# A change to a kernel

A Trainium2 kernel in raw Bass. Each change is traced through the code before it is run; then its result is given, and at the end why.

## The inputs

From the reference program:

~~~python
kernel_name = 'mk_xattn_ffn_d1_seqx_r8_cd3f0d'
~~~

The reference program's inputs, by name, type and shape:

~~~text
x: float32 [4, 256, 256]
itok_BxS_13_99985: int32 [4, 256]
ctx_2048: float32 [4, 256, 256]
L0_ffn_router_weight: float32 [16, 256]
L0_ffn_e_bias: float32 [16]
L0_ffn_w_up: float32 [16, 256, 128]
L0_ffn_w_down: float32 [16, 128, 256]
L0_ffn_shared_up: float32 [256, 512]
L0_ffn_shared_down: float32 [512, 256]
~~~

## The kernel

This version passes the check below. Parts that the changes do not touch are left out, as marked.

~~~python
import concourse.bass as bass
from concourse import mybir
from contextlib import ExitStack
F32, F32R, BF16, I32 = mybir.dt.float32, mybir.dt.float32r, mybir.dt.bfloat16, mybir.dt.int32
ALU, ACT = mybir.AluOpType, mybir.ActivationFunctionType
AXX = mybir.AxisListType.X
P = 128
TOKENS, D = 1024, 256
KB = D // P
NT = TOKENS // P
CHUNKS, CT = 2, 4
CW = CT * P
E1, F1, VOCAB = 4, 256, 12500
PER_EXPERT = VOCAB // E1
E2, F2, K2 = 16, 128, 2
GROUPS, GE = 4, 4
SH = 512
SB = SH // P
EPS = 1e-5
# ... lines 20 to 26 stand in the diff
NG = 8
FIRST = 5
# ... lines 29 to 31 left out
def build(nc, x, token_ids, ctx_w, router_w, e_bias, w_up, w_down, shared_up, shared_down, out):
    ctx = ExitStack()
    with ctx:
        def sb(name, shape, dt=F32):
            return ctx.enter_context(nc.sbuf_tensor(name, shape, dt))
        def sem(name):
            return ctx.enter_context(nc.semaphore(name))
        slots = nc.dram_tensor("slots", [SLOT_TILES * P, ROW], F32, kind="Internal").ap()
        routed = nc.dram_tensor("routed", [K2 * TOKENS, D], F32, kind="Internal").ap()
        X = sb("X", [P, NT, D])
        rows = sb("rows", [P, NT * K2 * ROW])
        rows_v = rows[:, :].rearrange("p (t k r) -> p t k r", t=NT, k=K2)
        back = rows[:, 0:NT * K2 * D].rearrange("p (t r) -> p t r", t=NT)
        XThi = sb("XThi", [P, KB, TOKENS], F32R)
        XTlo = sb("XTlo", [P, KB, TOKENS], F32R)
# ... lines 47 to 55 stand in the diff
        SUlo = sb("SUlo", [P, KB, SH], F32R)
        sd_raw = sb("sd_raw", [P, SB, D])
        SDhi = sb("SDhi", [P, SB, D], F32R)
        SDlo = sb("SDlo", [P, SB, D], F32R)
        WU = sb("WU", [P, E2 * KB * F2])
        WD = sb("WD", [P, E2 * D])
        ids = sb("ids", [P, TOKENS], I32)
        code = sb("code", [P, TOKENS], BF16)
        sg = sb("sg", [P, 4, CW])
        sq = sb("sq", [P, 4, CW])
        act1 = sb("act1", [P, 4, CW])
# ... lines 67 to 73 stand in the diff
        shift = sb("shift", [P, NT])
        var = sb("var", [P, NT])
# ... lines 76 to 86 left out
        ident = sb("ident", [P, P])
        before = sb("before", [P, P], BF16)
        ones = sb("ones", [P, P], BF16)
        lower_group = sb("lower_group", [P, GROUPS, GROUPS])
        expert_no = sb("expert_no", [P, E2])
# ... lines 92 to 94 left out
        ones_f = sb("ones_f", [P, E2])
        SC = sb("SC", [P, NT, E2])
        biased = sb("biased", [P, NT, E2])
        def over_ids(at, words):
            return ids[:, at:at + words].bitcast(F32)
        pairs = over_ids(0, 192).rearrange("p (n s) -> p n s", s=6)
        gscore = sb("gscore", [P, NT, GROUPS])
        beats = over_ids(192, 128).rearrange("p (t g o) -> p t g o", g=GROUPS, o=GROUPS)
        ties = over_ids(320, 128).rearrange("p (t g o) -> p t g o", g=GROUPS, o=GROUPS)
        grank = sb("grank", [P, NT, GROUPS])
        masked = sb("masked", [P, NT, E2])
        top = sb("top", [P, NT, 8])
        top_i = sb("top_i", [P, NT, 8], mybir.dt.uint32)
        cand = over_ids(448, 256).rearrange("p (k t e) -> p k t e", k=K2, t=NT)
        hit = sb("hit", [P, K2, NT, E2])
        chosen = sb("chosen", [P, NT, E2], BF16)
        pv = sb("pv", [P, K2, NT])
        psum_w = sb("psum_w", [P, NT])
        over = over_ids(704, 128).rearrange("p (e t) -> p e t", e=E2)
# ... lines 114 to 119 stand in the diff
        past = yTs[0:1, 0, :].rearrange("p (n e) -> p n e", e=E2)
        texp = sb("texp", [1, 32])
        texp_i = sb("texp_i", [1, 32], I32)
        misc = [ctx.enter_context(nc.psum_tensor(f"misc{i}", [P, CW], F32)) for i in range(2)]
        H = [ctx.enter_context(nc.psum_tensor(f"H{i}", [P, CW], F32)) for i in range(4)]
        YT = [ctx.enter_context(nc.psum_tensor(f"YT{i}", [P, CW], F32)) for i in range(2)]
        W_BANKS = [H[2], H[3], YT[0], YT[1]]
        x_in = [sem(f"x_in{c}") for c in range(CHUNKS)]
        ids_in, ctx_in, rw_in, bias_in = sem("ids_in"), [sem(f"ctx_in{h}") for h in range(2)], sem("rw_in"), sem("bias_in")
        su_in, sd_in, wu_in, wd_in = sem("su_in"), sem("sd_in"), sem("wu_in"), sem("wd_in")
        pads_out = sem("pads_out")
        consts = sem("consts")
        dve_chain = sem("dve_chain")
        normed = sem("normed")
        moved = sem("moved")
        hi_done = sem("hi_done")
        misc_free = sem("misc_free")
        w_moved = sem("w_moved")
        whi_done = sem("whi_done")
        wlo_done = sem("wlo_done")
        shi_done = sem("shi_done")
# ... lines 141 to 147 stand in the diff
        ghi_done, glo_done = sem("ghi_done"), sem("glo_done")
        y_done = sem("y_done")
        yT_saved = sem("yT_saved")
        scored = sem("scored")
        chosen_ready = sem("chosen_ready")
        spots_ready = sem("spots_ready")
        weighed = sem("weighed")
# ... lines 155 to 167 left out
        out_ready = sem("out_ready")
        out_done = sem("out_done")
# ... lines 170 to 179 stand in the diff
        slots_t = slots.rearrange("(n p) r -> n p r", p=P)
        block = ctx.enter_context(nc.Block())
        @block.sync
        def _(sp):
            for c in range(CHUNKS):
                sp.dma_start(X[:, c * CT:(c + 1) * CT, :], x_t[:, c * CT:(c + 1) * CT, :]).then_inc(x_in[c], 16)
# ... lines 186 to 191 left out
            sp.wait_ge(rows_out, 16 * K2 * NT)
# ... lines 193 to 208 left out
            for q in range(4):
                sp.wait_ge(out_ready, q + 1)
                sp.dma_start(out_t[:, 2 * q:2 * q + 2, :], X[:, 2 * q:2 * q + 2, :]).then_inc(out_done, 16)
# ... lines 212 to 214 left out
        def _(pool):
            n = [0]
# ... lines 217 to 223 stand in the diff
            const(pool.memset(pad_row[:], 0.0))
            const(pool.memset(ones[:], 1.0))
            const(pool.memset(ones_f[:], 1.0))
            pool.wait_ge(consts, n[0])
            const(pool.affine_select(out=ident[:], in_=ident[:], compare_op=ALU.not_equal, fill=1.0, base=0,
# ... lines 229 to 243 left out
            for k, (raw, hi, lo, landed) in enumerate(((su_raw, SUhi, SUlo, su_in), (sd_raw, SDhi, SDlo, sd_in))):
                pool.wait_ge(landed, 16)
                pool.tensor_copy(hi[:], raw[:]).then_inc(shi_done, 1)
                pool.wait_ge(shi_done, k + 1)
                pool.tensor_tensor(lo[:], raw[:], hi[:].bitcast(F32), ALU.subtract).then_inc(slo_done, 1)
            pool.wait_ge(consts, CONSTS)
            pool.wait_ge(wu_in, 16)
            pool.wait_ge(wd_in, 16)
            pool.dma_start(slots.rearrange("(n p) r -> p n r", p=P),
                           pad_row[:].unsqueeze(1).broadcast_to([P, SLOT_TILES, ROW])).then_inc(pads_out, 16)
            for t in range(NT):
# ... lines 255 to 264 stand in the diff
                        rows_v[:, t, k, :], None, bounds_check=SLOT_TILES * P - 1,
                        oob_is_err=False).then_inc(rows_out, 16)
            def scatter(b, n):
                pool.wait_ge(y_saved, n + 1)
                pool.wait_ge(dest_ready, n + 1)
                pool.sem_inc(scatters_begun, 1)
                pool.indirect_dma_start(
                    routed, bass.IndirectOffsetOnAxis(ap=dest[:, b:b + 1], axis=0),
                    Y[:, b, :], None, bounds_check=K2 * TOKENS - 1, oob_is_err=False).then_inc(y_out[b], 16)
# ... lines 274 to 276 left out
            for n_ in range(SLOT_TILES // NXS * NXS, SLOT_TILES):
                scatter(n_ % NXS, n_)
# ... lines 279 to 287 stand in the diff
                for j in range(CT):
                    last = pe.transpose(bank[:, j * P:(j + 1) * P],
                                        rows_v[:, c * CT + j, 0, kb * P:(kb + 1) * P], ident[:])
                last.then_inc(moved, 1)
            def transpose_w(e):
                for kb in range(KB):
                    for ib in range(KB):
                        last = pe.transpose(W_BANKS[e][:, kb * F1 + ib * P:kb * F1 + (ib + 1) * P],
                                            ctx_raw[:, e * KB + ib, kb * P:(kb + 1) * P], ident[:])
                last.then_inc(w_moved, 1)
            def split_product(dst, pairs_of, sg_check=False):
                terms = [t for (ahi, alo, bhi, blo) in pairs_of for t in ((ahi, bhi), (ahi, blo), (alo, bhi))]
                for j, (a, b) in enumerate(terms):
                    last = pe.matmul(dst, a, b, start=(j == 0), stop=(j == len(terms) - 1))
                return last
            def hidden(s):
                c, e = divmod(s, E1)
                if e == 0:
                    for kb in range(KB):
                        u = SPLITS.index(U_X[c][kb]) + 1
                        pe.wait_ge(hi_done, u)
                        pe.wait_ge(misc_free, U_X[c][kb] + 1)
                pe.wait_ge(whi_done, e + 1)
                pe.wait_ge(wlo_done, e + 1)
                for b in range(2):
                    n = 2 * s + b
                    if n >= 4:
                        pe.wait_ge(sq_done, n - 3)
                    w = slice(b * P, (b + 1) * P)
                    cw = slice(c * CW, (c + 1) * CW)
                    split_product(H[n % 4][:], [(WThi[:, e, kb, w], WTlo[:, e, kb, w],
                                                 XThi[:, kb, cw], XTlo[:, kb, cw]) for kb in range(KB)]
                                  ).then_inc(h_ready, 1)
            def project(s):
                c, e = divmod(s, E1)
                if e == 0:
                    if c:
                        pe.wait_ge(yT_saved, 2 * c)
                    else:
                        pe.wait_ge(wlo_done, E1)
                for b in range(2):
# ... lines 329 to 331 left out
                    for db in range(KB):
                        w = slice(db * P, (db + 1) * P)
                        g = n % NG
                        terms = ((WThi, Ghi), (WThi, Glo), (WTlo, Ghi))
                        for j, (a, gg) in enumerate(terms):
                            last = pe.matmul(YT[db][:], a[:, e, b, w], gg[:, g, :],
                                             start=(e == 0 and b == 0 and j == 0),
                                             stop=(e == E1 - 1 and b == 1 and j == 2))
                last.then_inc(y_done, 1)
            def transpose_back(c):
                for half in range(2):
                    bank = use(U_BACK[c][half])
                    pe.wait_ge(yT_saved, 2 * c + 2)
                    for j in range(2):
                        for db in range(KB):
                            t = 2 * half + j
                            last = pe.transpose(bank[:, j * D + db * P:j * D + (db + 1) * P],
# ... lines 349 to 368 stand in the diff
                    pe.wait_ge(slo_done, 1)
                    pe.wait_ge(sq_done, n - 3)
                    w = slice(ib * P, (ib + 1) * P)
                    cw = slice(c * CW, (c + 1) * CW)
                    split_product(H[n % 4][:], [(SUhi[:, kb, w], SUlo[:, kb, w],
                                                 XThi[:, kb, cw], XTlo[:, kb, cw]) for kb in range(KB)]
# ... lines 375 to 381 stand in the diff
                    t = c * CT + j
                    if t >= 2:
                        pe.wait_ge(sd_added, t - 1)
                    tw = slice(j * P, (j + 1) * P)
                    g = [(NBLK + SB * c + ib) % NG for ib in range(SB)]
                    split_product(YT[t % 2][:, 0:D], [(Ghi[:, g[ib], tw], Glo[:, g[ib], tw],
                                                       SDhi[:, ib, :], SDlo[:, ib, :]) for ib in range(SB)]
                                  ).then_inc(sd_ready, 1)
            pe.wait_ge(consts, CONSTS)
            for e in range(2):
                pe.wait_ge(ctx_in[0], 16)
                transpose_w(e)
            for kb in range(KB):
                transpose_x(0, kb, U_X[0][kb], normed, CT)
            for e in range(2, E1):
                pe.wait_ge(ctx_in[1], 16)
# ... lines 398 to 413 stand in the diff
            hidden(5)
            project(3)
            hidden(6)
            transpose_back(0)
            project(4)
            hidden(7)
            project(5)
            project(6)
            project(7)
# ... lines 423 to 438 stand in the diff
            pe.matmul(ranks, before[:], chosen[:].rearrange("p t e -> p (t e)"), start=True, stop=False)
            for t in range(NT - 1):
                pe.matmul(bank[:, (t + 1) * E2:NT * E2].rearrange("p (t e) -> p t e", e=E2), ones[:],
                          chosen[:, t:t + 1, :].broadcast_to([P, NT - 1 - t, E2]),
                          start=False, stop=(t == NT - 2))
            for t in range(NT):
# ... lines 445 to 451 stand in the diff
                n = base + k
                pe.wait_ge(xs_in[k % NXS], NXS * n + (16 - NXS * (k % NXS)))
                if not (isinstance(base, int) and n < 2):
                    pe.wait_ge(xt_saved, n - 1)
                for kb in range(KB):
                    last = pe.transpose(misc[k % 2][:, kb * P:(kb + 1) * P],
                                        XS[:, k % NXS, kb * P:(kb + 1) * P], ident[:])
                last.then_inc(xt_ready, 1)
            def slot_up(base, k):
# ... lines 461 to 465 left out
                for kb in range(KB):
                    last = pe.matmul(H[k % 2][:, 0:P], WU_now[:, k % 2, kb * F2:(kb + 1) * F2],
                                     XST[:, k % 2, kb * P:(kb + 1) * P], start=(kb == 0), stop=(kb == KB - 1))
                last.then_inc(up_ready, 1)
# ... lines 470 to 477 left out
            pe.wait_ge(misc_free, U_RANK + 1)
            pe.wait_ge(sd_added, NT)
            pe.wait_ge(sq_done, NBLK + CHUNKS * SB)
# ... lines 481 to 498 left out
        def _(act):
            for h in range(2):
                act.dma_start(ctx_raw[:, h * E1:(h + 1) * E1, :],
                              ctx_w.rearrange("e (b p) d -> p (e b) d", p=P)[:, h * E1:(h + 1) * E1, :]
# ... lines 503 to 518 stand in the diff
            def take(n, func):
                act.wait_ge(h_ready, n + 1)
                if n >= 4:
                    act.wait_ge(act_ready, n - 3)
                i = nc.scalar.activation(sg[:, n % 4, :], H[n % 4][:], func)
                if func == ACT.Relu:
                    i.then_inc(sq_done, 1)
                    return
                nc.scalar.activation(sq[:, n % 4, :], H[n % 4][:], ACT.Square).then_inc(sq_done, 1)
            def act_hi(n):
# ... lines 529 to 531 left out
                nc.scalar.activation(Ghi[:, n % NG, :], act1[:, n % 4, :], ACT.Copy).then_inc(ghi_done, 1)
# ... lines 533 to 538 left out
            def save_y(c):
                act.wait_ge(y_done, E1 * (c + 1))
                if c:
                    act.wait_ge(moved, U_BACK[c - 1][1] + 1)
                for db in range(KB):
                    nc.scalar.activation(yTs[:, db, :], YT[db][:], ACT.Copy).then_inc(yT_saved, 1)
            def apply_norm(call, tiles=CT):
                c = call % CHUNKS
                act.wait_ge(stats_ready, call + 1)
                for t in range(c * CT, c * CT + tiles):
                    nc.scalar.activation(rows_v[:, t, 0, 0:D], X[:, t, :], ACT.Identity, bias=shift[:, t:t + 1],
                                         scale=rstd[:, t:t + 1]).then_inc(normed, 1)
            def w_hi(e):
# ... lines 552 to 561 stand in the diff
            apply_norm(0, 2)
            x_hi(0, U_X[0])
# ... lines 564 to 566 left out
            apply_norm(1)
            hi_step(0)
            take_step(1)
            x_hi(1, U_X[1])
            hi_step(1)
# ... lines 572 to 578 stand in the diff
            hi_step(4)
# ... lines 580 to 582 left out
            hi_step(6)
# ... lines 584 to 598 stand in the diff
                take(NBLK + SB + ib, ACT.Relu)
            for ib in range(SB):
                act_hi(NBLK + SB + ib)
            def slot_save_x(base, k):
# ... lines 603 to 606 left out
                nc.scalar.activation(XST[:, k % 2, :], misc[k % 2][:, 0:D], ACT.Copy).then_inc(xt_saved, 1)
            def slot_relu(base, k):
# ... lines 609 to 612 left out
                nc.scalar.activation(R[:, k % 2, :], H[k % 2][:, 0:P], ACT.Relu).then_inc(r_ready, 1)
            def slot_save_y(base, k):
# ... lines 615 to 619 left out
                nc.scalar.activation(Y[:, k % NXS, :], YT[k % 2][:, 0:D], ACT.Copy,
                                     scale=meta[:, bass.ds(2 * n, 1)].bitcast(F32)).then_inc(y_saved, 1)
# ... lines 622 to 639 left out
        def _(dve):
            chain = [0]
# ... lines 642 to 647 stand in the diff
                then(ins)
                settle()
            V = nc.vector
# ... lines 651 to 665 stand in the diff
                link(V.tensor_scalar(var[:, cs], mv[:, cs, 1], EPS, None, ALU.add))
                link(V.tensor_scalar(guess[:, cs], var[:, cs].bitcast(I32), 1, None, ALU.arith_shift_right))
                link(V.tensor_scalar(y.bitcast(I32), guess[:, cs], -1.0, float(0x5F3759DF), ALU.mult, ALU.add))
                for _ in range(3):
                    link(V.tensor_tensor(var[:, cs], y, y, ALU.mult))
                    link(V.tensor_tensor(var[:, cs], var[:, cs], minus_half_var[:, cs], ALU.mult))
                    link(V.scalar_tensor_tensor(out=y, in0=var[:, cs], scalar=1.5, in1=y, op0=ALU.add, op1=ALU.mult))
                V.scalar_tensor_tensor(out=shift[:, cs], in0=mv[:, cs, 0], scalar=-1.0, in1=y, op0=ALU.mult,
                                       op1=ALU.mult).then_inc(stats_ready, 1)
            def w_lo(e):
                dve.wait_ge(whi_done, e + 1)
                V.tensor_tensor(WTlo[:, e], W_BANKS[e][:].rearrange("p (k n) -> p k n", k=KB),
# ... lines 678 to 699 stand in the diff
                    dve.wait_ge(y_done, (n - NG) // 2 + 1)
                V.tensor_tensor(Glo[:, n % NG, :], act1[:, n % 4, :], Ghi[:, n % NG, :].bitcast(F32),
                                ALU.subtract).then_inc(glo_done, 1)
            def act_step(s):
                c, e = divmod(s, E1)
                cw = slice(c * CW, (c + 1) * CW)
# ... lines 706 to 711 left out
                for b in range(2):
# ... lines 713 to 716 left out
                    V.tensor_tensor(act1[:, n % 4, :], sg[:, n % 4, :], sq[:, n % 4, :],
                                    ALU.mult).then_inc(act_ready, 1)
# ... lines 719 to 721 left out
            def shared_act(n):
                dve.wait_ge(sq_done, n + 1)
                dve.wait_ge(ghi_done, n - 3)
                dve.wait_ge(glo_done, n - 3)
                V.tensor_tensor(act1[:, n % 4, :], sg[:, n % 4, :], sg[:, n % 4, :], ALU.mult).then_inc(act_ready, 1)
            def add_back(c):
                for half in range(2):
                    u = U_BACK[c][half]
                    t = c * CT + 2 * half
                    dve.wait_ge(moved, u + 1)
# ... lines 732 to 814 stand in the diff
            act_step(1)
            x_lo(1, U_X[1])
            lo_step(1)
            encode(1)
# ... lines 819 to 825 stand in the diff
            lo_step(4)
            add_back(0)
# ... lines 828 to 872 stand in the diff
            V.tensor_scalar(texp_i[:], texp[:], float(E2 - 1), None, ALU.min).then_inc(texp_ready, 1)
# ... lines 874 to 881 stand in the diff
                shared_act(n)
            for n in range(NBLK + SB, NBLK + 2 * SB):
                act_lo(n)
            for t in range(CT):
# ... lines 886 to 893 left out
            def slot_act(base, k):
# ... lines 895 to 898 left out
                V.tensor_tensor(AT[:, k % 2, :], R[:, k % 2, :], R[:, k % 2, :], ALU.mult).then_inc(a_ready, 1)
# ... lines 900 to 909 left out
            def pick_up(base, k, e):
# ... lines 911 to 913 left out
                V.tensor_copy(WU_now[:, k % 2, :], WU[:, bass.ds(e * (KB * F2), KB * F2)]).then_inc(up_picked, 1)
            def pick_down(base, k, e):
# ... lines 916 to 918 left out
                V.tensor_copy(WD_now[:, k % 2, :], WD[:, bass.ds(e * D, D)]).then_inc(down_picked, 1)
# ... lines 920 to 952 left out
            for q in range(4):
# ... lines 954 to 956 left out
                V.tensor_tensor(X[:, tw, :], X[:, tw, :], back[:, tw, D:2 * D], ALU.add).then_inc(out_ready, 1)
# ... lines 958 to 974 left out
~~~

## The check

Each version is built for the chip and then run in the instruction-level simulator with its race detector on. The run must end, and the outputs must be finite and agree with the reference within bounds. A version can fail by a data race, a semaphore race, a deadlock, NaN or inf, wrong values, a read of memory that it has not written, or a refusal by the build. The simulator fills memory that was never written with NaN and refuses most reads of bytes that still belong to an earlier tile.

## Change 1, to the kernel above

~~~diff
--- before.py
+++ after.py
@@ -20,7 +20,7 @@
 ROW = D + 2
 SLOT_TILES = (K2 * TOKENS - E2) // P + E2
 OUT_OF_BOUNDS = 4096
-CONSTS = 15
+CONSTS = 14
 NXS = 4
 STEPS = CHUNKS * E1
 NBLK = 2 * STEPS
@@ -47,9 +47,8 @@
         ctx_raw = sb("ctx_raw", [P, E1 * KB, D])
         WThi = sb("WThi", [P, E1, KB, F1], F32R)
         WTlo = sb("WTlo", [P, E1, KB, F1], F32R)
-        rw_raw = sb("rw_raw", [P, D])
-        RWhi = sb("RWhi", [P, KB, P], F32R)
-        RWlo = sb("RWlo", [P, KB, P], F32R)
+        rw_raw = sb("rw_raw", [E2, D])
+        RWT = sb("RWT", [P, KB, E2])
         bias = sb("bias", [P, E2])
         su_raw = sb("su_raw", [P, KB, SH])
         SUhi = sb("SUhi", [P, KB, SH], F32R)
@@ -67,7 +66,6 @@
         Ghi = sb("Ghi", [P, NG, CW], F32R)
         Glo = sb("Glo", [P, NG, CW], F32R)
         yTs = sb("yTs", [P, KB, CW])
-        logits_T = sb("logits_T", [E2, CW])[:]
         stats = sb("stats", [P, NT, 6])
         mv = sb("mv", [P, NT, 2])
         rstd = sb("rstd", [P, NT])
@@ -114,6 +112,7 @@
         tiles_of = sb("tiles_of", [P, E2])
         tiles_to = sb("tiles_to", [P, E2])
         first = sb("first", [P, E2])
+        picked = sb("picked", [P, K2, NT, E2])
         place = over_ids(832, 128).rearrange("p (t e) -> p t e", e=E2)
         spot = sb("spot", [P, K2, NT])
         spot_i = sb("spot_i", [P, K2, NT], I32)
@@ -141,7 +140,6 @@
         slo_done = sem("slo_done")
         stats_ready = sem("stats_ready")
         copied = sem("copied")
-        logits_saved = sem("logits_saved")
         h_ready = sem("h_ready")
         sq_done = sem("sq_done")
         act_ready = sem("act_ready")
@@ -170,10 +168,12 @@
         U_X = [[0, 1], [2, 3]]
         U_RW = 4
         U_BACK = [[5, 6], [7, 8]]
-        U_X2 = [[9, 10], [13, 14]]
-        U_LOGITS = [[11, 12], [15, 16]]
-        U_RANK = 17
-        SPLITS = [0, 1, 2, 3, 4, 9, 10, 13, 14]
+        U_X2 = [[9, 10], [11, 12]]
+        U_LOGITS = 13
+        U_RANK = 14
+        SPLITS = [0, 1, 2, 3, 9, 10, 11, 12]
+        def bank_of(u):
+            return YT[U_X2[1].index(u)] if u in U_X2[1] else misc[u % 2]
         x_t = x.rearrange("b (s p) d -> p (b s) d", p=P)
         out_t = out.rearrange("b (s p) d -> p (b s) d", p=P)
         routed_t = routed.rearrange("(t p k) d -> p t (k d)", p=P, k=K2)
@@ -217,7 +217,6 @@
             def const(ins):
                 n[0] += 1
                 ins.then_inc(consts, 1)
-            const(pool.memset(rw_raw[:], 0.0))
             const(pool.memset(ident[:], 0.0))
             const(pool.memset(before[:], 1.0))
             const(pool.memset(lower_group[:], 1.0))
@@ -255,10 +254,10 @@
                 pool.wait_ge(normed, NT + (t // CT + 1) * CT)
                 pool.tensor_copy(rows_v[:, t, 1, 0:D], rows_v[:, t, 0, 0:D]).then_inc(copied, 1)
             pool.wait_ge(pads_out, 16)
+            pool.wait_ge(weighed, 1)
             pool.wait_ge(spots_ready, 1)
             pool.wait_ge(copied, NT)
             for t in range(NT):
-                pool.wait_ge(weighed, t // CT + 1)
                 for k in range(K2):
                     pool.indirect_dma_start(
                         slots, bass.IndirectOffsetOnAxis(ap=spot_i[:, k, t:t + 1], axis=0),
@@ -279,9 +278,12 @@
         @block.tensor
         def _(pe):
             def use(u):
-                if u >= 2:
-                    pe.wait_ge(misc_free, u - 1)
-                return misc[u % 2]
+                if u in U_X2[1]:
+                    pe.wait_ge(yT_saved, 2 * CHUNKS)
+                elif u >= 2:
+                    before_it = u - 2 if u < U_LOGITS else u - 4
+                    pe.wait_ge(misc_free, before_it + 1)
+                return bank_of(u)
             def transpose_x(c, kb, u, reader_sem, value):
                 bank = use(u)
                 pe.wait_ge(reader_sem, value)
@@ -349,20 +351,18 @@
                                                 yTs[:, db, t * P:(t + 1) * P], ident[:])
                     last.then_inc(moved, 1)
             def route(c):
-                bank = use(U_LOGITS[c][0])
-                for u in (U_X2[c][1], U_RW):
-                    pe.wait_ge(hi_done, SPLITS.index(u) + 1)
-                    pe.wait_ge(misc_free, u + 1)
-                cw = slice(c * CW, (c + 1) * CW)
-                split_product(bank[:], [(RWhi[:, kb, :], RWlo[:, kb, :], XThi[:, kb, cw], XTlo[:, kb, cw])
-                                        for kb in range(KB)]).then_inc(moved, 1)
-            def route_back(c):
-                bank = use(U_LOGITS[c][1])
-                pe.wait_ge(logits_saved, c + 1)
-                for j in range(CT):
-                    last = pe.transpose(bank[:, j * E2:(j + 1) * E2], logits_T[:, j * P:(j + 1) * P],
-                                        ident[0:E2, 0:E2])
-                last.then_inc(moved, 1)
+                bank = use(U_LOGITS)
+                pe.wait_ge(misc_free, U_RW + 1)
+                pe.wait_ge(hi_done, SPLITS.index(U_X2[c][1]) + 1)
+                pe.wait_ge(misc_free, U_X2[c][1] + 1)
+                for t in range(c * CT, (c + 1) * CT):
+                    tw = slice(t * P, (t + 1) * P)
+                    terms = [(part, kb) for part in (XThi, XTlo) for kb in range(KB)]
+                    for j, (part, kb) in enumerate(terms):
+                        last = pe.matmul(bank[:, t * E2:(t + 1) * E2], part[:, kb, tw].bitcast(F32), RWT[:, kb, :],
+                                         start=(j == 0), stop=(j == len(terms) - 1))
+                if c == CHUNKS - 1:
+                    last.then_inc(moved, 1)
             def shared_up_blocks(c, blocks):
                 for ib in blocks:
                     n = NBLK + SB * c + ib
@@ -375,7 +375,7 @@
                                   ).then_inc(h_ready, 1)
             def shared_down_tiles(c):
                 pe.wait_ge(slo_done, 2)
-                pe.wait_ge(yT_saved, 2 * CHUNKS)
+                pe.wait_ge(misc_free, U_X2[1][1] + 1)
                 pe.wait_ge(ghi_done, NBLK + SB * (c + 1))
                 pe.wait_ge(glo_done, NBLK + SB * (c + 1))
                 for j in range(CT):
@@ -398,16 +398,17 @@
                 transpose_w(e)
             hidden(0)
             hidden(1)
+            hidden(2)
             for kb in range(KB):
                 transpose_x(1, kb, U_X[1][kb], normed, 2 * CT)
-            hidden(2)
             project(0)
             hidden(3)
             project(1)
             bank = use(U_RW)
             pe.wait_ge(rw_in, 16)
             for kb in range(KB):
-                last = pe.transpose(bank[:, kb * P:(kb + 1) * P], rw_raw[:, kb * P:(kb + 1) * P], ident[:])
+                last = pe.transpose(bank[:, kb * E2:(kb + 1) * E2], rw_raw[:, kb * P:(kb + 1) * P],
+                                    ident[0:E2, 0:E2])
             last.then_inc(moved, 1)
             hidden(4)
             project(2)
@@ -423,16 +424,11 @@
             transpose_back(1)
             for kb in range(KB):
                 transpose_x(0, kb, U_X2[0][kb], normed, 3 * CT)
-            route(0)
-            route_back(0)
-            shared_up_blocks(0, (0, 1))
             for kb in range(KB):
                 transpose_x(1, kb, U_X2[1][kb], normed, 4 * CT)
-            shared_up_blocks(0, (2,))
+            route(0)
             route(1)
-            shared_up_blocks(0, (3,))
-            route_back(1)
-            shared_up_blocks(1, (0, 1))
+            shared_up_blocks(0, (0, 1, 2))
             bank = use(U_RANK)
             pe.wait_ge(chosen_ready, CHUNKS)
             ranks = bank[:, 0:NT * E2]
@@ -445,7 +441,8 @@
                 last = pe.matmul(bank[:, NT * E2:(NT + 1) * E2], ones[:], chosen[:, t, :],
                                  start=(t == 0), stop=(t == NT - 1))
             last.then_inc(moved, 1)
-            shared_up_blocks(1, (2, 3))
+            shared_up_blocks(0, (3,))
+            shared_up_blocks(1, range(SB))
             shared_down_tiles(0)
             shared_down_tiles(1)
             def slot_transpose(base, k):
@@ -503,16 +500,12 @@
                               ).then_inc(ctx_in[h], 16)
             act.dma_start(ids[:], token_ids.rearrange("(o b) s -> o (b s)", o=1).broadcast_to([P, TOKENS])
                           ).then_inc(ids_in, 16)
-            act.wait_ge(consts, 1)
-            act.dma_start(rw_raw[0:E2, :], router_w).then_inc(rw_in, 16)
+            act.dma_start(rw_raw[:], router_w).then_inc(rw_in, 16)
             act.dma_start(bias[:], e_bias.rearrange("(o e) -> o e", o=1).broadcast_to([P, E2])
                           ).then_inc(bias_in, 16)
             def split_hi(u, dst):
                 act.wait_ge(moved, u + 1)
-                src = misc[u % 2][:]
-                if len(dst.shape) == 3:
-                    src = misc[u % 2][:, 0:dst.shape[1] * dst.shape[2]].rearrange("p (k n) -> p k n", k=dst.shape[1])
-                nc.scalar.activation(dst, src, ACT.Copy).then_inc(hi_done, 1)
+                nc.scalar.activation(dst, bank_of(u)[:], ACT.Copy).then_inc(hi_done, 1)
             def x_hi(c, uses):
                 for kb in range(KB):
                     split_hi(uses[kb], XThi[:, kb, c * CW:(c + 1) * CW])
@@ -552,10 +545,9 @@
                 act.wait_ge(w_moved, e + 1)
                 nc.scalar.activation(WThi[:, e], W_BANKS[e][:].rearrange("p (k n) -> p k n", k=KB),
                                      ACT.Copy).then_inc(whi_done, 1)
-            def scores(c):
-                act.wait_ge(moved, U_LOGITS[c][1] + 1)
-                nc.scalar.activation(SC[:, c * CT:(c + 1) * CT, :],
-                                     misc[U_LOGITS[c][1] % 2][:, 0:CT * E2].rearrange("p (t e) -> p t e", e=E2),
+            def scores():
+                act.wait_ge(moved, U_LOGITS + 1)
+                nc.scalar.activation(SC[:], bank_of(U_LOGITS)[:, 0:NT * E2].rearrange("p (t e) -> p t e", e=E2),
                                      ACT.Sigmoid).then_inc(scored, 1)
             w_hi(0)
             w_hi(1)
@@ -572,7 +564,6 @@
             take_step(2)
             hi_step(2)
             take_step(3)
-            split_hi(U_RW, RWhi[:])
             hi_step(3)
             take_step(4)
             take_step(5)
@@ -584,15 +575,13 @@
             take_step(7)
             hi_step(7)
             save_y(1)
+            apply_norm(2)
             x_hi(0, U_X2[0])
             apply_norm(3, 2)
-            scores(0)
-            for ib in range(2):
+            x_hi(1, U_X2[1])
+            scores()
+            for ib in range(SB):
                 take(NBLK + ib, ACT.Relu)
-            x_hi(1, U_X2[1])
-            for ib in range(2, SB):
-                take(NBLK + ib, ACT.Relu)
-            scores(1)
             for ib in range(SB):
                 act_hi(NBLK + ib)
             for ib in range(SB):
@@ -642,6 +631,9 @@
             def then(ins):
                 chain[0] += 1
                 ins.then_inc(dve_chain, 1)
+                return chain[0]
+            def after(count):
+                dve.wait_ge(dve_chain, count)
             def settle():
                 dve.wait_ge(dve_chain, chain[0])
             def link(ins):
@@ -651,15 +643,13 @@
             def apply_norm(t):
                 V.tensor_scalar(rows_v[:, t, 0, 0:D], X[:, t, :], mv[:, t, 0:1], rstd[:, t:t + 1], ALU.subtract,
                                 ALU.mult).then_inc(normed, 1)
-            def norm_stats(c):
-                ts_ = range(c * CT, (c + 1) * CT)
-                for t in ts_:
-                    then(V.bn_stats(stats[:, t, :], X[:, t, :]))
+            def norm_stats(t):
+                then(V.bn_stats(stats[:, t, :], X[:, t, :]))
+            def norm_scale(c):
                 settle()
-                for t in ts_:
+                for t in range(c * CT, (c + 1) * CT):
                     then(V.bn_aggr(mv[:, t, :], stats[:, t, :]))
                 settle()
-            def norm_scale(c):
                 cs = slice(c * CT, (c + 1) * CT)
                 y = rstd[:, cs]
                 then(V.tensor_scalar(minus_half_var[:, cs], mv[:, cs, 1], EPS, -0.5, ALU.add, ALU.mult))
@@ -678,22 +668,20 @@
                                 WThi[:, e].bitcast(F32), ALU.subtract).then_inc(wlo_done, 1)
             def split_lo(u, hi, lo):
                 dve.wait_ge(hi_done, SPLITS.index(u) + 1)
-                src = misc[u % 2][:]
-                if len(hi.shape) == 3:
-                    src = misc[u % 2][:, 0:hi.shape[1] * hi.shape[2]].rearrange("p (k n) -> p k n", k=hi.shape[1])
-                V.tensor_tensor(lo, src, hi.bitcast(F32), ALU.subtract).then_inc(misc_free, 1)
+                V.tensor_tensor(lo, bank_of(u)[:], hi.bitcast(F32), ALU.subtract).then_inc(misc_free, 1)
             def x_lo(c, uses):
                 for kb in range(KB):
                     cw = slice(c * CW, (c + 1) * CW)
                     split_lo(uses[kb], XThi[:, kb, cw], XTlo[:, kb, cw])
-            def encode(c):
-                if c == 0:
-                    dve.wait_ge(ids_in, 16)
+            def encode(c, bounds=range(1, E1)):
                 cw = slice(c * CW, (c + 1) * CW)
-                link(V.tensor_scalar(code[:, cw], ids[:, cw], float(PER_EXPERT), None, ALU.is_ge))
-                for e in range(2, E1):
-                    link(V.scalar_tensor_tensor(out=code[:, cw], in0=ids[:, cw], scalar=float(e * PER_EXPERT),
-                                                in1=code[:, cw], op0=ALU.is_ge, op1=ALU.add))
+                for e in bounds:
+                    if e == 1:
+                        dve.wait_ge(ids_in, 16)
+                        link(V.tensor_scalar(code[:, cw], ids[:, cw], float(PER_EXPERT), None, ALU.is_ge))
+                    else:
+                        link(V.scalar_tensor_tensor(out=code[:, cw], in0=ids[:, cw], scalar=float(e * PER_EXPERT),
+                                                    in1=code[:, cw], op0=ALU.is_ge, op1=ALU.add))
             def act_lo(n):
                 dve.wait_ge(ghi_done, n + 1)
                 if n >= NG:
@@ -732,83 +720,90 @@
                     V.tensor_tensor(X[:, t:t + 2, :].rearrange("p t d -> p (t d)"), misc[u % 2][:],
                                     X[:, t:t + 2, :].rearrange("p t d -> p (t d)"), ALU.add).then_inc(misc_free, 1)
                 dve.wait_ge(misc_free, U_BACK[c][1] + 1)
-            def save_logits(c):
-                u = U_LOGITS[c][0]
-                dve.wait_ge(moved, u + 1)
-                V.tensor_copy(logits_T, misc[u % 2][0:E2, :]).then_inc(misc_free, 1)
-                dve.wait_ge(misc_free, u + 1)
-                dve.sem_inc(logits_saved, 1)
-            def score_groups(c):
-                tw = slice(c * CT, (c + 1) * CT)
-                gw = slice(c * CT * GROUPS, (c + 1) * CT * GROUPS)
-                dve.wait_ge(scored, c + 1)
-                V.tensor_tensor(biased[:, tw, :], SC[:, tw, :], bias[:].unsqueeze(1).broadcast_to([P, CT, E2]),
+            def choose():
+                dve.wait_ge(scored, 1)
+                V.tensor_tensor(biased[:], SC[:], bias[:].unsqueeze(1).broadcast_to([P, NT, E2]),
                                 ALU.add).then_inc(misc_free, 1)
-                dve.wait_ge(misc_free, U_LOGITS[c][1] + 1)
-                s4 = biased[:, tw, :].rearrange("p t (g e) -> p (t g) e", g=GROUPS)
-                then(V.tensor_tensor(pairs[:, gw, 0:3], s4[:, :, 0:3], s4[:, :, 1:4], ALU.add))
-                then(V.tensor_tensor(pairs[:, gw, 3:5], s4[:, :, 0:2], s4[:, :, 2:4], ALU.add))
-                link(V.tensor_tensor(pairs[:, gw, 5:6], s4[:, :, 0:1], s4[:, :, 3:4], ALU.add))
-                gs = gscore[:, tw, :]
-                then(V.tensor_reduce(gs.rearrange("p t g -> p (t g)"), pairs[:, gw, :], AXX, ALU.max))
-            def choose_groups(c):
-                tw = slice(c * CT, (c + 1) * CT)
-                s4 = biased[:, tw, :].rearrange("p t (g e) -> p (t g) e", g=GROUPS)
-                gs = gscore[:, tw, :]
-                settle()
-                other = gs.unsqueeze(2).broadcast_to([P, CT, GROUPS, GROUPS])
-                own = gs.unsqueeze(3).broadcast_to([P, CT, GROUPS, GROUPS])
-                then(V.tensor_tensor(beats[:, tw], other, own, ALU.is_gt))
-                link(V.tensor_tensor(ties[:, tw], other, own, ALU.is_equal))
-                link(V.tensor_tensor(ties[:, tw], ties[:, tw],
-                                     lower_group[:].unsqueeze(1).broadcast_to([P, CT, GROUPS, GROUPS]), ALU.mult))
-                link(V.tensor_tensor(beats[:, tw], beats[:, tw], ties[:, tw], ALU.add))
-                link(V.tensor_reduce(grank[:, tw, :], beats[:, tw], AXX, ALU.add))
+                dve.wait_ge(misc_free, U_LOGITS + 1)
+                s4 = biased[:].rearrange("p t (g e) -> p (t g) e", g=GROUPS)
+                then(V.tensor_tensor(pairs[:, :, 0:3], s4[:, :, 0:3], s4[:, :, 1:4], ALU.add))
+                then(V.tensor_tensor(pairs[:, :, 3:5], s4[:, :, 0:2], s4[:, :, 2:4], ALU.add))
+                link(V.tensor_tensor(pairs[:, :, 5:6], s4[:, :, 0:1], s4[:, :, 3:4], ALU.add))
+                link(V.tensor_reduce(gscore[:].rearrange("p t g -> p (t g)"), pairs[:], AXX, ALU.max))
+                other = gscore[:].unsqueeze(2).broadcast_to([P, NT, GROUPS, GROUPS])
+                own = gscore[:].unsqueeze(3).broadcast_to([P, NT, GROUPS, GROUPS])
+                then(V.tensor_tensor(ties[:], other, own, ALU.is_equal))
+                beaten = then(V.tensor_tensor(beats[:], other, own, ALU.is_gt))
+                after(beaten - 1)
+                link(V.tensor_tensor(ties[:], ties[:],
+                                     lower_group[:].unsqueeze(1).broadcast_to([P, NT, GROUPS, GROUPS]), ALU.mult))
+                link(V.tensor_tensor(beats[:], beats[:], ties[:], ALU.add))
+                link(V.tensor_reduce(grank[:], beats[:], AXX, ALU.add))
                 link(V.scalar_tensor_tensor(
-                    out=masked[:, tw, :].rearrange("p t (g e) -> p (t g) e", g=GROUPS),
-                    in0=grank[:, tw, :].rearrange("p t g -> p (t g)").unsqueeze(2).broadcast_to([P, CT * GROUPS, GE]),
+                    out=masked[:].rearrange("p t (g e) -> p (t g) e", g=GROUPS),
+                    in0=grank[:].rearrange("p t g -> p (t g)").unsqueeze(2).broadcast_to([P, NT * GROUPS, GE]),
                     scalar=2.0, in1=s4, op0=ALU.is_lt, op1=ALU.mult))
-            def choose_experts(c):
-                tw = slice(c * CT, (c + 1) * CT)
-                link(V.tensor_scalar(masked[:, tw, :], masked[:, tw, :], 0.0, None, ALU.add))
-                for t in range(c * CT, (c + 1) * CT):
-                    then(V.max(top[:, t, :], masked[:, t, :]))
-                settle()
-                for t in range(c * CT, (c + 1) * CT):
+                link(V.tensor_scalar(masked[:], masked[:], 0.0, None, ALU.add))
+                best = [then(V.max(top[:, t, :], masked[:, t, :])) for t in range(NT)]
+                for t in range(NT):
+                    after(best[t])
                     then(V.max_index(top_i[:, t, :], top[:, t, :], masked[:, t, :]))
                 settle()
                 for k in range(K2):
-                    then(V.tensor_tensor(hit[:, k, tw, :], expert_no[:].unsqueeze(1).broadcast_to([P, CT, E2]),
-                                         top_i[:, tw, k:k + 1].broadcast_to([P, CT, E2]), ALU.is_equal))
+                    then(V.tensor_tensor(hit[:, k], expert_no[:].unsqueeze(1).broadcast_to([P, NT, E2]),
+                                         top_i[:, :, k:k + 1].broadcast_to([P, NT, E2]), ALU.is_equal))
                 settle()
-                V.tensor_tensor(chosen[:, tw, :], hit[:, 0, tw, :], hit[:, 1, tw, :], ALU.add
-                                ).then_inc(chosen_ready, 1)
-            def weigh(c):
-                tw = slice(c * CT, (c + 1) * CT)
-                link(V.tensor_tensor(cand[:, :, tw, :], hit[:, :, tw, :],
-                                     SC[:, tw, :].unsqueeze(1).broadcast_to([P, K2, CT, E2]), ALU.mult))
-                link(V.tensor_reduce(pv[:, :, tw], cand[:, :, tw, :], AXX, ALU.add))
-                link(V.scalar_tensor_tensor(out=psum_w[:, tw], in0=pv[:, 0, tw], scalar=1.0, in1=pv[:, 1, tw],
-                                            op0=ALU.mult, op1=ALU.add))
-                link(V.tensor_scalar(psum_w[:, tw], psum_w[:, tw], 1e-20, None, ALU.add))
-                link(V.reciprocal(psum_w[:, tw], psum_w[:, tw]))
-                for k in range(K2):
-                    then(V.tensor_tensor(rows_v[:, tw, k, D], pv[:, k, tw], psum_w[:, tw], ALU.mult))
-                settle()
+                V.tensor_tensor(chosen[:], hit[:, 0], hit[:, 1], ALU.add).then_inc(chosen_ready, 1)
+            def weigh_and_place():
+                w = then(V.tensor_tensor(picked[:], hit[:], SC[:].unsqueeze(1).broadcast_to([P, K2, NT, E2]),
+                                         ALU.mult))
+                after(w)
+                w = then(V.tensor_reduce(pv[:], picked[:], AXX, ALU.add))
+                after(w)
+                w = then(V.tensor_tensor(psum_w[:], pv[:, 0], pv[:, 1], ALU.add))
+                rank_bank = bank_of(U_RANK)
+                dve.wait_ge(moved, U_RANK + 1)
+                s = then(V.tensor_tensor(over[:],
+                                         rank_bank[:, NT * E2:(NT + 1) * E2].unsqueeze(2).broadcast_to([P, E2, NT]),
+                                         starts[:].unsqueeze(1).broadcast_to([P, E2, NT]), ALU.is_gt))
+                after(w)
+                w = then(V.tensor_scalar(psum_w[:], psum_w[:], 1e-20, None, ALU.add))
+                after(s)
+                s = then(V.tensor_reduce(tiles_of[:], over[:], AXX, ALU.add))
+                after(w)
+                w = then(V.reciprocal(psum_w[:], psum_w[:]))
+                after(s)
+                s = then(V.tensor_tensor_scan(tiles_to[:], ones_f[:], tiles_of[:], 0.0, ALU.mult, ALU.add))
+                after(w)
+                then(V.tensor_tensor(rows_v[:, :, 0, D], pv[:, 0], psum_w[:], ALU.mult))
+                after(s)
+                s = then(V.tensor_tensor(first[:], tiles_to[:], tiles_of[:], ALU.subtract))
+                w = then(V.tensor_tensor(rows_v[:, :, 1, D], pv[:, 1], psum_w[:], ALU.mult))
+                after(s)
+                V.scalar_tensor_tensor(out=place[:], in0=first[:].unsqueeze(1).broadcast_to([P, NT, E2]),
+                                       scalar=float(P), in1=rank_bank[:, 0:NT * E2].rearrange("p (t e) -> p t e", e=E2),
+                                       op0=ALU.mult, op1=ALU.add).then_inc(misc_free, 1)
+                dve.wait_ge(misc_free, U_RANK + 1)
+                link(V.tensor_tensor(cand[:], hit[:], place[:].unsqueeze(1).broadcast_to([P, K2, NT, E2]), ALU.mult))
                 dve.sem_inc(weighed, 1)
+                link(V.tensor_reduce(spot[:], cand[:], AXX, ALU.add))
+                V.tensor_copy(spot_i[:], spot[:]).then_inc(spots_ready, 1)
             dve.wait_ge(x_in[0], 16)
-            norm_stats(0)
+            for t in range(CT):
+                norm_stats(t)
             norm_scale(0)
             for t in (2, 3):
                 apply_norm(t)
             w_lo(0)
             w_lo(1)
+            encode(0, (1, 2))
             x_lo(0, U_X[0])
             dve.wait_ge(x_in[1], 16)
-            norm_stats(1)
+            for t in range(CT, NT):
+                norm_stats(t)
+            w_lo(2)
+            encode(0, (3,))
             norm_scale(1)
-            w_lo(2)
-            encode(0)
             act_step(0)
             w_lo(3)
             lo_step(0)
@@ -819,7 +814,9 @@
             act_step(2)
             lo_step(2)
             act_step(3)
-            split_lo(U_RW, RWhi[:], RWlo[:])
+            dve.wait_ge(moved, U_RW + 1)
+            V.tensor_copy(RWT[:], bank_of(U_RW)[:, 0:KB * E2].rearrange("p (k e) -> p k e", k=KB)
+                          ).then_inc(misc_free, 1)
             lo_step(3)
             act_step(4)
             act_step(5)
@@ -828,45 +825,25 @@
             act_step(6)
             lo_step(5)
             lo_step(6)
-            norm_stats(0)
             act_step(7)
+            for t in range(CT):
+                norm_stats(t)
             lo_step(7)
             norm_scale(0)
-            for t in range(CT):
-                apply_norm(t)
             dve.wait_ge(bias_in, 16)
             dve.wait_ge(consts, CONSTS)
             add_back(1)
-            norm_stats(1)
-            x_lo(0, U_X2[0])
+            for t in range(CT, NT):
+                norm_stats(t)
             norm_scale(1)
             for t in (6, 7):
                 apply_norm(t)
-            save_logits(0)
-            score_groups(0)
+            x_lo(0, U_X2[0])
             x_lo(1, U_X2[1])
-            choose_groups(0)
-            choose_experts(0)
-            save_logits(1)
-            score_groups(1)
-            choose_groups(1)
-            choose_experts(1)
-            weigh(0)
-            rank_bank = misc[U_RANK % 2]
-            dve.wait_ge(moved, U_RANK + 1)
-            link(V.tensor_tensor(over[:], rank_bank[:, NT * E2:(NT + 1) * E2].unsqueeze(2).broadcast_to([P, E2, NT]),
-                                 starts[:].unsqueeze(1).broadcast_to([P, E2, NT]), ALU.is_gt))
-            link(V.tensor_reduce(tiles_of[:], over[:], AXX, ALU.add))
-            link(V.tensor_tensor_scan(tiles_to[:], ones_f[:], tiles_of[:], 0.0, ALU.mult, ALU.add))
-            link(V.tensor_tensor(first[:], tiles_to[:], tiles_of[:], ALU.subtract))
-            V.scalar_tensor_tensor(out=place[:], in0=first[:].unsqueeze(1).broadcast_to([P, NT, E2]),
-                                   scalar=float(P), in1=rank_bank[:, 0:NT * E2].rearrange("p (t e) -> p t e", e=E2),
-                                   op0=ALU.mult, op1=ALU.add).then_inc(misc_free, 1)
-            dve.wait_ge(misc_free, U_RANK + 1)
-            link(V.tensor_tensor(cand[:], hit[:], place[:].unsqueeze(1).broadcast_to([P, K2, NT, E2]), ALU.mult))
-            link(V.tensor_reduce(spot[:], cand[:], AXX, ALU.add))
-            V.tensor_copy(spot_i[:], spot[:]).then_inc(spots_ready, 1)
-            weigh(1)
+            choose()
+            weigh_and_place()
+            for n in range(NBLK, NBLK + SB):
+                shared_act(n)
             link(V.tensor_tensor(past, tiles_to[0:1, :].unsqueeze(1).broadcast_to([1, 32, E2]),
                                  tile_no[:].unsqueeze(2).broadcast_to([1, 32, E2]), ALU.is_le))
             link(V.tensor_reduce(texp[:], past, AXX, ALU.add))
@@ -874,8 +851,6 @@
             def add_shared(t):
                 dve.wait_ge(sd_ready, t + 1)
                 V.tensor_tensor(X[:, t, :], YT[t % 2][:, 0:D], X[:, t, :], ALU.add).then_inc(sd_added, 1)
-            for n in range(NBLK, NBLK + SB):
-                shared_act(n)
             for n in range(NBLK, NBLK + SB):
                 act_lo(n)
             for n in range(NBLK + SB, NBLK + 2 * SB):
~~~

### Trace

1. The diff in order.
 - CONSTS goes 15 to 14; the pool memset of `rw_raw` goes, and act's `wait_ge(consts, 1)` goes with it.
 - `rw_raw` becomes [16, 256]; `RWhi`/`RWlo` become `RWT` [128, 2, 16] F32; `logits_T` and `logits_saved` go; `picked` is added.
 - Uses are renumbered: U_X2[1]=[11,12] in YT[0]/YT[1], U_LOGITS=13, U_RANK=14; SPLITS drops use 4.
 - Pool waits `weighed` once.
 - PE: `use`, `route`, the placement of `hidden(2)`, the RW transpose, and the order of the shared blocks change.
 - ACT: `split_hi`, one `scores()`, an added `apply_norm(2)`, and the removed RW split.
 - DVE: `after`, split `norm_stats`/`norm_scale`, `encode` in pieces, `choose`, `weigh_and_place`, the RW copy, and the removed `apply_norm(t)` loop for tiles 0 to 3 of the second norm.

2. CONSTS. One `const(pool.memset(...))` is removed and the count drops by one, so 14 agrees. Act's DMA now fills all 16 rows of `rw_raw`, and PE reads only those 16 after `rw_in` reaches 16. The transpose of [16, 128] with `ident[0:E2, 0:E2]` gives [128, 16] per kb. Closed.

3. RWT. DVE waits `moved` 5, copies 32 columns of misc[0], then increments `misc_free`. PE's `route` waits `misc_free` at `U_RW + 1` = 5. Every byte of `RWT` is written before it is read.

4. Does the `misc_free` count match the uses? DVE increments in program order: uses 0,1; 2,3; RW 4; back 5,6; back 7,8; 9,10; 11,12; choose 13; place 14. `x_lo(1, U_X[1])` precedes the RW copy, and add_back(0) follows it. Value u+1 therefore marks use u. On PE, `moved` is incremented in the same order 0 to 14. `hi_done` runs through eight SPLITS, and ACT's order 0,1,2,3,9,10,11,12 matches. The counts hold.

5. Banks. Use 13 is misc[1], whose last user is use 9: `before_it` = 9, so the wait is 10. Use 14 is misc[0], last user 10, and the wait is 11. Uses 11 and 12 overwrite YT after `yT_saved` reaches 4, which follows ACT's copies of the last projection. `shared_down_tiles` then waits `misc_free` 13, which is DVE's last read of YT[1]. ACT's read came before, since DVE waited `hi_done`. Closed by those waits.

6. `route` runs eight small accumulation groups in one bank. Each group opens with start and finishes before the next opens. The Trainium skill's page on PSUM says `first_mm` clears bits and not data, so finished columns survive. Operands are both read as F32, lhsT [128,128] and rhs [128,16], with output [128,16]. Route(1) calls `use(13)` again, a wait already met. Closed.

7. `hidden(2)` now precedes the transposes of chunk 1. Could that deadlock? It needs `whi_done` and `wlo_done` at 3 and `sq_done` at 1 and 2. DVE reaches `w_lo(2)` after bn_stats of tiles 4 to 7, needing only `x_in[1]` and ACT's w_hi(2). The ACT lines 564 to 566 between `x_hi(0)` and `apply_norm(1)` are left out, so where the first takes sit cannot be confirmed; no cycle shows in the printed lines.

8. `choose` and `weigh_and_place`. `after(beaten - 1)` covers `ties`, and the next link settles everything, `beats` included. Each max_index waits its own max. In the two interleaved chains each consumer waits its producer's `w` or `s` count; `place` waits `s`, which is `first`. `over_ids` regions come after the last `encode`, on the same engine with links. Both weight columns of `rows_v` are settled by the link on `cand` before `sem_inc(weighed, 1)`. `cand` is separate from `picked`. These orders hold.

9. Who increments `normed`, and can a wait be met by the wrong ones? First pass: ACT `apply_norm(0, 2)` gives 2, DVE tiles 2,3 give 2, total 4. ACT `apply_norm(1)` comes after `x_hi(0, U_X[0])`, which needs the transposes that waited for 4, and brings it to 8. Sound.
 Second pass: the removed loop had DVE normalise tiles 0 to 3 and later 6,7, in that order on one queue. ACT's `apply_norm(3, 2)` came only after `x_hi(0, U_X2[0])`. Now ACT's `apply_norm(2)` does tiles 0 to 3, while DVE still does 6,7.

10. PE waits `normed` at 3*CT = 12 before transposing tiles 0 to 3, and pool waits NT + CT = 12 before copying them. Starting at 8, ACT may add 1 to 4 and DVE may add 2. If DVE's two land after ACT's first two, the value is 12 while tiles 2 and 3 are not yet rewritten.
 Does anything hold DVE back? After `norm_scale(0)` it waits `bias_in`, `consts` and, in add_back(1), `moved` 8 and 9. Those come from `transpose_back(1)`, which waits `yT_saved` 4. ACT's `save_y(1)` supplies that value and sits before `apply_norm(2)` on its queue, so it says nothing about `apply_norm(2)`.

11. DVE then runs bn_stats for tiles 4 to 7, `norm_scale(1)` and `apply_norm(t)` for 6 and 7. The printed waits there are on `dve_chain` alone. `x_lo(0, U_X2[0])`, which would order DVE behind ACT's later work, now comes after those two tiles. The Trainium skill's overview says engines synchronise only through semaphores, so ACT's four increments and DVE's two are unordered.

12. On likely timing, DVE has the add-back, four bn_stats, the aggregation and a long linked chain before tile 6, while ACT has four activations of 256 columns. ACT probably gets there first and the values probably come out right. The ordering still rests on timing, and the wait for 12 can be met by different sets of increments on one semaphore.

13. Ranking. Capacity shrinks on balance and the counts of steps 2 to 6 hold. The one fault is `normed`: two engines increment it concurrently across a threshold of 12. A race detector would be expected to report this as a semaphore race; the same fault could instead surface as a data race on `rows_v` tiles 2 and 3 between ACT's write and PE's transpose. The forecast is a semaphore race.

Verdict before the run: it fails with a semaphore race (chance of passing: 10 in 100).

### Result

The version failed with a semaphore race.

~~~text
SemaphoreRace: DVE (I-1916) increments semaphore 114:normed from 12 to 13 and is not ordered after PE (I-636)'s wait for it >= 12, which can be met by Activation (I-1286) (incremented it to 9), Activation (I-1287) (incremented it to 10), Activation (I-1288) (incremented it to 11), Activation (I-1289) (incremented it to 12) and also by Activation (I-1286) (incremented it to 9), Activation (I-1287) (incremented it to 10), Activation (I-1288) (incremented it to 11) and this update: on hardware the wait may pass after either.
~~~

## Trying a fix

Steps 9 to 11: the message's DVE update of `normed` is `apply_norm(6)`, Activation's four are `apply_norm(2)`, PE's wait is 3*CT = 12. DVE must wait for those four. Separately, `choose` increments `chosen_ready` once, but PE still waits for `CHUNKS` = 2, a hidden deadlock.

~~~diff
--- before.py
+++ after.py
@@ -431,5 +431,5 @@
             shared_up_blocks(0, (0, 1, 2))
             bank = use(U_RANK)
-            pe.wait_ge(chosen_ready, CHUNKS)
+            pe.wait_ge(chosen_ready, 1)
             ranks = bank[:, 0:NT * E2]
             pe.matmul(ranks, before[:], chosen[:].rearrange("p t e -> p (t e)"), start=True, stop=False)
@@ -837,4 +837,5 @@
                 norm_stats(t)
             norm_scale(1)
+            dve.wait_ge(normed, 3 * CT)
             for t in (6, 7):
                 apply_norm(t)
~~~

From 8, only ACT's four increments can bring `normed` to 12, so DVE's two now follow the counted ones, for pool's wait too. ACT needs only the third `stats_ready`, already given, so the new wait closes no cycle. PE's wait for `chosen_ready` now matches its single increment. The remaining risk is a fault later in the interleaved chains, which this run did not reach, or in the left-out lines. Chance of passing: 85 in 100.

The patched version passed the check.

The run confirms that both edits together pass; `chosen_ready` was not tested alone, and the patched version was not run on a chip. The patch cures the race but gives up overlap of ACT's tiles 0 to 3 with DVE's 6 and 7. Putting `x_lo(0, U_X2[0])` back before that loop would also order them (not run). "ACT needs only the third `stats_ready`" leaves out `save_y(1)`, which is ahead on ACT's queue and waits `y_done`; DVE's passing `add_back(1)` already implies that, so the new wait still closes no cycle.

## Why change 1 failed

The rule comes from the message: a wait on a count stands for a set of increments only if no other set can reach it.

Before the change, in the second pass, DVE wrote tiles 0 to 3 itself, then 6 and 7; ACT's `apply_norm(3, 2)` followed `x_hi(0, U_X2[0])`, so no other set could reach the threshold.

The second rule: a wait may not ask for a higher count than the increments that can come before it reach.

A chip could give wrong values: PE or Pool could read stale rows if DVE arrived early (not run).

The trace in hindsight. The forecast was right. Steps 9 to 11 decided it.

Step 13, "The one fault is `normed`", is false. Step 8 passed over a second: PE keeps `pe.wait_ge(chosen_ready, CHUNKS)`, while `choose()` increments once, where `choose_experts` did so per chunk. On the printed lines PE would wait for ever (not run alone); the patched version waits for 1.

Step 7, "needing only `x_in[1]` and ACT's w_hi(2)", is false: `encode(0, (1, 2))` before it waits `ids_in`, and `x_lo(0, U_X[0])` waits `hi_done`. Its deadlock doubt rested on left-out lines; the patched version keeps that order of `hidden(2)` and ran to the end.

To carry over. When work on a shared counting semaphore moves between engines or past a wait, check that each threshold can be met by one set of increments only; when per-chunk steps merge, recount the waits on their semaphores.
